# Five-pass graph network stack over a dense 5120-node adjacency matrix

A Trainium2 kernel in raw Bass, and a series of changes to it. Each change is traced through the code, then its result is given.

The first phase streams the adjacency matrix through `raw` in ten column groups; PE forms a product with `E`, transposes each block through `turned`, ACT copies it to `whole`, and SP stores it in `adj_t`. Five passes then reread `adj_t` tiles into four slots, split each into `high` and `low`, and multiply it by the split node features, sometimes for two passes at once. `Plan` is computed in Python and assigns each tile a step; PE, ACT and DVE walk the same steps and do a finished row's follow-up work at fixed delays after `end_step`. Row weighing shares `aux[1]`, two `feat_t` buffers and one `weighed` bank, while the layer norms of passes 0 and 3 use two `cen` and two `sq` buffers chosen by `r % 2`. Counting semaphores order all of this across engines, and within VectorE where one instruction needs another's result.

## The inputs

The reference program's inputs, by name, type and shape:

~~~text
x: float32 [5120, 64]
adj: float32 [5120, 5120]
L0_gnn_W_u: float32 [64, 64]
L0_gnn_diag_u: float32 [2048]
L0_gnn_par_u: float32 [2]
L0_gnn_W_i: float32 [64, 64]
L0_gnn_diag_i: float32 [3072]
L0_gnn_par_i: float32 [2]
L0_gnn_ln_gamma: float32 [64]
L0_gnn_ln_beta: float32 [64]
L2_gnn_weights: float32 [4, 64, 64]
L2_gnn_bias: float32 [64]
L3_gnn_W: float32 [64, 64]
L3_gnn_b: float32 [64]
~~~

## The kernel

This version passes the check below.

~~~python
import concourse.bass as bass
from concourse import mybir
from contextlib import ExitStack
import numpy as np
F32 = mybir.dt.float32
F32R = mybir.dt.float32r
ALU = mybir.AluOpType
ACT = mybir.ActivationFunctionType
AX = mybir.AxisListType
P = 128
N = 5120
D = 64
U = 2048
B = 512
SUB = B // P
NB = N // B
NT = N // P
HALVES = 2
HS = SUB // HALVES
PASSES = 5
SLOTS = 4
LAG = 2
OWN_BANKS = 3
EPS = 1e-5
RD = SUB * D
class Chain:
    def __init__(self, eng, sem):
        self.eng, self.sem, self.n = eng, sem, 0
    def step(self, ins):
        ins.then_inc(self.sem, 1)
        self.n += 1
        self.eng.wait_ge(self.sem, self.n)
WEIGH = [(5,), (3,), (3,), (3, 7), ()]
MAKE = [(4,), (), (2,), (2, 7, 9), ()]
SPLIT = [5, 3, 3, 10, None]
class Plan:
    def __init__(self):
        self.tiles = []
        self.step_tile = []
        self.rows = []
        self.ended = {}
        self.row_no = {}
        self.end_step = {}
        self.first_own, self.last_own, self.first_dual, self.last_dual = {}, {}, {}, {}
        self.dual_rows = []
        self.has_part = set()
        ready = {(0, m): 0 for m in range(NB)}
        turns = set()
        covered = {(0, m): set() for m in range(NB)}
        for p in range(PASSES):
            order = list(range(NB)) if p % 2 == 0 else list(range(NB))[::-1]
            cols = {m: [k for k in order if k not in covered[p, m]] for m in order}
            late = order[0] if p else None
            seq = []
            head = order[:OWN_BANKS] if p else []
            seq += [(m, k) for m in head for k in cols[m] if k != late]
            seq += [(m, k) for m in head for k in cols[m] if k == late]
            seq += [(m, k) for m in order if m not in head for k in cols[m]]
            left = {m: len(cols[m]) for m in order}
            for m in order:
                covered[p + 1, m] = set()
            for m, k in seq:
                while ready[p, k] > len(self.step_tile) or \
                        left[m] == 1 and turns & {len(self.step_tile) + d for d in WEIGH[p]}:
                    self.step_tile.append(None)
                step, n = len(self.step_tile), len(self.tiles)
                dual = p + 1 < PASSES and ready.get((p + 1, k), 1 << 30) <= step + LAG
                self.step_tile.append(n)
                self.tiles.append((p, m, k, dual))
                self.first_own.setdefault((p, m), n)
                self.last_own[p, m] = n
                if dual:
                    covered[p + 1, m].add(k)
                    if (p + 1, m) not in self.first_dual:
                        self.first_dual[p + 1, m] = n
                        self.dual_rows.append((p + 1, m))
                    self.last_dual[p + 1, m] = n
                left[m] -= 1
                if left[m] == 0:
                    turns |= {step + d for d in WEIGH[p]}
                    self.row_no[p, m] = len(self.rows)
                    self.end_step[p, m] = step
                    self.ended.setdefault(step, []).append(len(self.rows))
                    self.rows.append((p, m))
                    if SPLIT[p] is not None:
                        ready[p + 1, m] = step + SPLIT[p]
        self.tile_step = {n: s for s, n in enumerate(self.step_tile) if n is not None}
        self.steps = len(self.step_tile) + 6
        self.step_tile += [None] * 6
        turns = sorted((self.end_step[p, m] + d, self.row_no[p, m], j)
                       for (p, m) in self.rows for j, d in enumerate(WEIGH[p]))
        self.weigh_no = {(r, j): q for q, (_, r, j) in enumerate(turns)}
        self.own_no, self.dual_no, count = {}, {}, 0
        for s, n in enumerate(self.step_tile):
            if n is not None:
                count += 1
                self.own_no[n] = count
            n = self.step_tile[s - LAG] if s >= LAG else None
            if n is not None and self.tiles[n][3]:
                count += 1
                self.dual_no[n] = count
        events = sorted((self.end_step[p, m] + d, -d, self.row_no[p, m], j)
                        for (p, m) in self.rows for j, d in enumerate(MAKE[p]))
        self.made_no = {(r, j): i + 1 for i, (_, _, r, j) in enumerate(events)}
        self.part_saved_in = {}
        for i, row in enumerate(self.dual_rows):
            p, m = row
            s = max(self.tile_step[self.last_dual[row]] + LAG, self.end_step[p - 1, m]) + 2
            self.part_saved_in.setdefault(s, []).append(i)
    def used_no(self, n):
        return self.dual_no.get(n, self.own_no[n])
    def rows_at(self, step, delay, *passes):
        return [r for r in self.ended.get(step - delay, []) if self.rows[r][0] in passes]
    def turns_at(self, step, delay=0):
        return [(r, j) for r, (p, m) in enumerate(self.rows) for j, d in enumerate(WEIGH[p])
                if self.end_step[p, m] + d == step - delay]
def gnn_stack(nc, x_d, adj_d, wu_d, du_d, pu_d, wi_d, di_d, pi_d, gam_d, bet_d, w2_d, b2_d, w3_d, b3_d, out_d):
    plan = Plan()
    ctx = ExitStack()
    with ctx:
        def sb(name, shape, dt=F32, stack=ctx):
            return stack.enter_context(nc.sbuf_tensor(name, shape, dt))
        def sem(name):
            return ctx.enter_context(nc.semaphore(name))
        adj_t = nc.dram_tensor("adj_t", (NB, NB, P, SUB, B), F32, kind="Internal").ap()
        whole = [sb(f"whole{s}", [P, SUB, B]) for s in range(2)]
        high = [sb(f"high{s}", [P, SUB, B], F32R) for s in range(2)]
        low = [sb(f"low{s}", [P, SUB, B], F32R) for s in range(2)]
        X = sb("X", [P, NT, D])
        E = sb("E", [P, NT, D])
        R = sb("R", [P, NT, D])
        t_cur = sb("t_cur", [P, SUB, 2 * D], F32R)
        deg_part = sb("deg_part", [P, NT, NB])
        dis = sb("dis", [P, NT])
        diag = sb("diag", [P, NT])
        par = sb("par", [P, 4])
        total = sb("total", [P, NT])
        rstd = sb("rstd", [P, NT])
        minus_half = sb("minus_half", [P, NT])
        gam = sb("gam", [P, D])
        bet = sb("bet", [P, D])
        b2 = sb("b2", [P, D])
        b3 = sb("b3", [P, D])
        w_in = sb("w_in", [D, 2, D])
        w2 = sb("w2", [D, 4, D])
        w3 = sb("w3", [D, D])
        ident = sb("ident", [P, P])
        fold = sb("fold", [P, D])
        with ExitStack() as early:
            raw = sb("raw", [P, NB, SUB, B], F32, early)
            h_acc = sb("h_acc", [P, NB, B], F32, early)
            S = sb("S", [P, NT, D], F32, early)
            ego_t = [sb(f"ego_t{i}", [D, B], F32, early) for i in range(2)]
            sq_early = [sb(f"sq_early{i}", [P, SUB, D], F32, early) for i in range(2)]
        whole += [sb(f"whole{s}", [P, SUB, B]) for s in range(2, SLOTS)]
        high += [sb(f"high{s}", [P, SUB, B], F32R) for s in range(2, SLOTS)]
        low += [sb(f"low{s}", [P, SUB, B], F32R) for s in range(2, SLOTS)]
        part = sb("part", [P, NB, B])
        y_sb = [sb(f"y_sb{i}", [P, B]) for i in range(2)]
        feat_t = [sb(f"feat_t{i}", [D, B]) for i in range(2)]
        cen = [sb(f"cen{i}", [P, SUB, D]) for i in range(2)]
        sq = [sb(f"sq{i}", [P, SUB, D]) for i in range(2)]
        feats = [None, sb("feats1", [P, NT, 2 * D], F32R)]
        feats[0] = sb("feats0", [P, NT, 2 * D], F32R)
        out_rows = sq
        turned = [ctx.enter_context(nc.psum_tensor(f"turned{h}", [P, HS, B], F32)) for h in range(HALVES)]
        acc = [ctx.enter_context(nc.psum_tensor(f"acc{i}", [P, B], F32)) for i in range(2)]
        aux = [ctx.enter_context(nc.psum_tensor(f"aux{i}", [P, B], F32)) for i in range(2)]
        own_bank = [acc[0][:, :], acc[1][:, :], turned[0][:, 0, :]]
        dual_bank = [turned[1][:, 0, :], turned[1][:, 1, :]]
        weighed = turned[0][:, 1, 0:RD].rearrange("p (a d) -> p a d", d=D)
        aux_rows = [a[:, 0:RD].rearrange("p (a d) -> p a d", d=D) for a in aux]
        raw_in = [sem(f"raw_in{s}") for s in range(NB)]
        whole_in = [sem(f"whole_in{s}") for s in range(SLOTS)]
        stored = [sem(f"stored{s}") for s in range(2)]
        weights_in = sem("weights_in")
        vectors_in = sem("vectors_in")
        x_in = sem("x_in")
        made = sem("made")
        half_turned = sem("half_turned")
        half_copied = sem("half_copied")
        high_ready = sem("high_ready")
        low_ready = sem("low_ready")
        used = sem("used")
        deg_summed = sem("deg_summed")
        h_added = sem("h_added")
        t_done = sem("t_done")
        t_high = sem("t_high")
        t_ready = sem("t_ready")
        centred = sem("centred")
        squared = sem("squared")
        var_ready = sem("var_ready")
        pow_ready = sem("pow_ready")
        ego_ready = sem("ego_ready")
        ego_turned = sem("ego_turned")
        ego_copied = sem("ego_copied")
        ego_mult = sem("ego_mult")
        e_ready = sem("e_ready")
        h_rows = sem("h_rows")
        multiplied = sem("multiplied")
        part_saved = sem("part_saved")
        y_saved = sem("y_saved")
        y_rows = sem("y_rows")
        y_copied = sem("y_copied")
        y_read = sem("y_read")
        rows_ready = sem("rows_ready")
        upper_ready = sem("upper_ready")
        feats_ready = sem("feats_ready")
        feat_turned = sem("feat_turned")
        feat_copied = sem("feat_copied")
        feat_mult = sem("feat_mult")
        mult_read = sem("mult_read")
        deg_ready = sem("deg_ready")
        dis_ready = sem("dis_ready")
        out_ready = sem("out_ready")
        out_stored = [sem(f"out_stored{i}") for i in range(2)]
        act_step = sem("act_step")
        dve_step = sem("dve_step")
        pool_step = sem("pool_step")
        adj_v = adj_d.rearrange("(m a p) (g k) -> p m a g k", a=SUB, p=P, k=B)
        x_v = x_d.rearrange("(t p) d -> p t d", p=P)
        out_v = out_d.rearrange("(m a p) d -> p m a d", a=SUB, p=P)
        adj_t_v = adj_t.rearrange("m k p a n -> p m k (a n)")
        WEIGHTS = [(w2[:, 0, :],), (w2[:, 1, :],), (w2[:, 2, :],), (w2[:, 3, :], w3[:, :]), ()]
        SOURCE = [(E,), (R,), (E,), (R, R), ()]
        MADE = [E, R, E, E]
        LN_START = [("start", m) for m in range(NB)]
        LN_H = [x for i in range(NB + 2) for x in ((("h", i),) if i < NB else ()) + ((("x", i - 2),) if i >= 2 else ())]
        LN_PASS = [(p, m) for p, m in plan.rows if p in (0, 3)]
        LN_NO = {x: i for i, x in enumerate(LN_START + LN_H + LN_PASS)}
        def features_made(r, j):
            return NB + plan.made_no[r, j]
        def of(m):
            return slice(m * SUB, (m + 1) * SUB)
        row_shape = [P, SUB, D]
        def over_features(v):
            return v.unsqueeze(2).broadcast_to(row_shape)
        def over_nodes(v):
            return v[:, :].unsqueeze(1).broadcast_to(row_shape)
        N_STEPS = plan.steps
        DUAL_NO = {row: i for i, row in enumerate(plan.dual_rows)}
        TOTAL_TILES = NB * NB
        block = ctx.enter_context(nc.Block())
        @block.sync
        def _(sp):
            sp.dma_start(X[:, :, :], x_v).then_inc(x_in, 16)
            for m in range(NB):
                sp.dma_start(raw[:, m], adj_v[:, m, :, 0, :]).then_inc(raw_in[m], 16)
            def store(g, m):
                sp.wait_ge(half_copied, g * (NB * 2) + (2 * m + 2))
                src = whole[m % 2][:, :, :].rearrange("p a n -> p (a n)")
                dst = adj_t_v[:, m, g] if isinstance(g, int) else \
                    adj_t_v[:, m, bass.ds(g, 1), :].rearrange("p g n -> p (g n)")
                sp.dma_start(dst, src).then_inc(stored[m % 2], 16)
            for m in range(NB):
                store(0, m)
                sp.wait_ge(deg_summed, m + 1)
                sp.dma_start(raw[:, m], adj_v[:, m, :, 1, :]).then_inc(raw_in[m], 16)
            with sp.Fori(1, NB - 1) as g:
                for m in range(NB):
                    store(g, m)
                    sp.wait_ge(deg_summed, g * NB + (m + 1))
                    sp.dma_start(raw[:, m], adj_v[:, m, :, bass.ds(g + 1, 1), :].rearrange("p a g k -> p a (g k)")) \
                        .then_inc(raw_in[m], 16)
            for m in range(NB):
                store(NB - 1, m)
            for s in range(2):
                sp.wait_ge(stored[s], 16 * TOTAL_TILES // 2)
            for n, (p, m, k, dual) in enumerate(plan.tiles):
                if n >= SLOTS:
                    sp.wait_ge(low_ready, TOTAL_TILES + n - SLOTS + 1)
                elif n < 2:
                    sp.wait_ge(low_ready, TOTAL_TILES)
                sp.dma_start(whole[n % SLOTS][:, :, :].rearrange("p a n -> p (a n)"), adj_t_v[:, m, k]) \
                    .then_inc(whole_in[n % SLOTS], 16)
        @block.tensor
        def _(pe):
            def multiply(v, slot, bank, start, stop):
                for i in range(SUB):
                    for piece in (high, low):
                        last = nc.tensor.matmul(bank, v[:, i, :], piece[slot][:, i, :],
                                                start=start and i == 0 and piece is high,
                                                stop=stop and i == SUB - 1 and piece is low)
                return last
            pe.wait_ge(made, 3)
            for m in range(NB + 1):
                if m < NB:
                    pe.wait_ge(ego_ready, m + 1)
                    if m >= 1:
                        pe.wait_ge(ego_copied, m)
                    for a in range(SUB):
                        last = nc.tensor.transpose(aux[0][0:D, a * P:(a + 1) * P], S[:, m * SUB + a, :], ident[:, :])
                    last.then_inc(ego_turned, 1)
                if m >= 1:
                    r = m - 1
                    if r == 0:
                        pe.wait_ge(weights_in, 16 * 4)
                    pe.wait_ge(ego_copied, r + 1)
                    if r >= 1:
                        pe.wait_ge(e_ready, r)
                    for a in range(SUB):
                        last = nc.tensor.matmul(aux[1][:, a * D:(a + 1) * D], ego_t[r % 2][:, a * P:(a + 1) * P],
                                                w_in[:, 0 if r * B < U else 1, :], start=True, stop=True)
                    last.then_inc(ego_mult, 1)
            def turn(g, m):
                for h in range(HALVES):
                    if isinstance(g, int) and g == 0 and m == 0:
                        pass
                    else:
                        pe.wait_ge(half_copied, g * (NB * 2) + (2 * m + h - 1))
                    for b in range(HS):
                        for a in range(SUB):
                            last = nc.tensor.transpose(turned[h][:, b, a * P:(a + 1) * P],
                                                       raw[:, m, a, (h * HS + b) * P:(h * HS + b + 1) * P], ident[:, :])
                    last.then_inc(half_turned, 1)
            def group(g):
                first = isinstance(g, int)
                if first:
                    pe.wait_ge(ego_copied, NB)
                else:
                    pe.wait_ge(t_ready, g)
                for m in range(NB):
                    if first:
                        pe.wait_ge(e_ready, m + 1)
                    pe.wait_ge(raw_in[m], g * 16 + 16)
                    for a in range(SUB):
                        for b in range(SUB):
                            last = nc.tensor.matmul(aux[0][:, b * D:(b + 1) * D], raw[:, m, a, b * P:(b + 1) * P],
                                                    E[:, m * SUB + a, :], start=(m == 0 and a == 0 and b == 0),
                                                    stop=(m == NB - 1 and a == SUB - 1), skip_group_check=True)
                last.then_inc(t_done, 1)
                turn(g, 0)
                for m in range(NB):
                    if m + 1 < NB:
                        turn(g, m + 1)
                    if m == 0:
                        pe.wait_ge(t_ready, g + 1)
                    pe.wait_ge(low_ready, g * NB + (m + 1))
                    if not (first and m < 2):
                        pe.wait_ge(h_added, g * NB + (m - 1))
                    multiply(t_cur, m % 2, acc[m % 2][:, :], True, True).then_inc(used, 1)
            group(0)
            with pe.Fori(1, NB) as g:
                group(g)
            pe.wait_ge(h_added, TOTAL_TILES)
            for m in range(NB):
                if m >= 2:
                    pe.wait_ge(centred, LN_NO["h", m - 2] + 1)
                for a in range(SUB):
                    last = nc.tensor.matmul(aux[m % 2][:, a * D:(a + 1) * D], h_acc[:, m, a * P:(a + 1) * P], fold[:, :],
                                            start=True, stop=True)
                last.then_inc(h_rows, 1)
            pe.wait_ge(centred, LN_NO["h", NB - 1] + 1)
            def aux_read(pe, r):
                p = plan.rows[r][0]
                if p == 0:
                    pe.wait_ge(y_read, r + 1)
                elif p == 1:
                    pe.wait_ge(feats_ready, NB + r + 1)
                elif p in (2, 3):
                    pe.wait_ge(rows_ready, features_made(r, 0))
                else:
                    pe.wait_ge(y_read, r - 3 * NB + 1)
            for s in range(N_STEPS):
                n = plan.step_tile[s]
                if n is not None:
                    p, m, k, dual = plan.tiles[n]
                    pe.wait_ge(low_ready, TOTAL_TILES + n + 1)
                    pe.wait_ge(feats_ready, k + 1 if p == 0 else NB + plan.row_no[p - 1, k] + 1)
                    first, last_one = plan.first_own[p, m] == n, plan.last_own[p, m] == n
                    number = NB * p + (m if p % 2 == 0 else NB - 1 - m)
                    if first and number >= OWN_BANKS:
                        pe.wait_ge(y_saved, number - OWN_BANKS + 1)
                    multiply(feats[p % 2][:, of(k)], n % SLOTS, own_bank[number % OWN_BANKS], first, last_one) \
                        .then_inc(multiplied, 1)
                for r in plan.rows_at(s, 1, *range(PASSES)):
                    pe.wait_ge(y_saved, r + 1)
                    if r >= 1:
                        aux_read(pe, r - 1)
                    for a in range(SUB):
                        last = nc.tensor.matmul(aux[0][:, a * D:(a + 1) * D], y_sb[r % 2][:, a * P:(a + 1) * P],
                                                fold[:, :], start=True, stop=True)
                    last.then_inc(y_rows, 1)
                for r, j in plan.turns_at(s):
                    q, (p, m) = plan.weigh_no[r, j], plan.rows[r]
                    if p == 1:
                        pe.wait_ge(y_copied, r - NB + 1)
                    else:
                        pe.wait_ge(rows_ready, features_made(r, j))
                    if q >= 1:
                        pe.wait_ge(feat_copied, q)
                    for a in range(SUB):
                        last = nc.tensor.transpose(aux[1][0:D, a * P:(a + 1) * P], SOURCE[p][j][:, m * SUB + a, :], ident[:, :])
                    last.then_inc(feat_turned, 1)
                for r, j in plan.turns_at(s, 1):
                    q, (p, m) = plan.weigh_no[r, j], plan.rows[r]
                    pe.wait_ge(feat_copied, q + 1)
                    if q >= 1:
                        pe.wait_ge(mult_read, q)
                    for a in range(SUB):
                        last = nc.tensor.matmul(weighed[:, a, :], feat_t[q % 2][:, a * P:(a + 1) * P], WEIGHTS[p][j],
                                                start=True, stop=True)
                    last.then_inc(feat_mult, 1)
                n = plan.step_tile[s - LAG] if s >= LAG else None
                if n is not None and plan.tiles[n][3]:
                    p, m, k, _ = plan.tiles[n]
                    row = (p + 1, m)
                    i = DUAL_NO[row]
                    pe.wait_ge(feats_ready, NB + plan.row_no[p, k] + 1)
                    first, last_one = plan.first_dual[row] == n, plan.last_dual[row] == n
                    if first and i >= 2:
                        pe.wait_ge(part_saved, i - 1)
                    multiply(feats[(p + 1) % 2][:, of(k)], n % SLOTS, dual_bank[i % 2], first, last_one) \
                        .then_inc(multiplied, 1)
        @block.scalar
        def _(act):
            chain = Chain(act, act_step)
            for dst, src in ((w_in[:, 0, :], wu_d), (w_in[:, 1, :], wi_d), (w3[:, :], w3_d),
                             (w2[:, :, :], w2_d.rearrange("k i o -> i k o"))):
                act.dma_start(dst, src).then_inc(weights_in, 16)
            for dst, src in ((diag[:, 0:U // P], du_d.rearrange("(t p) -> p t", p=P)),
                             (diag[:, U // P:NT], di_d.rearrange("(t p) -> p t", p=P)),
                             (par[:, 0:2], pu_d.partition_broadcast(P)), (par[:, 2:4], pi_d.partition_broadcast(P)),
                             (gam[:, :], gam_d.partition_broadcast(P)), (bet[:, :], bet_d.partition_broadcast(P)),
                             (b2[:, :], b2_d.partition_broadcast(P)), (b3[:, :], b3_d.partition_broadcast(P))):
                act.dma_start(dst, src, allow_slow_non_contiguous=True).then_inc(vectors_in, 16)
            def square(row, v, out):
                act.wait_ge(centred, LN_NO[row] + 1)
                nc.scalar.activation(out, v, ACT.Square).then_inc(squared, 1)
            def copy_ego(m):
                act.wait_ge(ego_turned, m + 1)
                if m >= 2:
                    act.wait_ge(ego_mult, m - 1)
                nc.scalar.activation(ego_t[m % 2][:, :], aux[0][0:D, :], ACT.Copy).then_inc(ego_copied, 1)
            for m in range(NB + 2):
                if m < NB:
                    square(("start", m), R[:, of(m), :], sq_early[m % 2][:, :, :])
                if m >= 2:
                    copy_ego(m - 2)
            def copy_turned(g, m):
                for h in range(HALVES):
                    act.wait_ge(half_turned, g * (NB * 2) + (2 * m + h + 1))
                    if h == 0 and not (isinstance(g, int) and m < 2):
                        act.wait_ge(stored[m % 2], g * (16 * NB // 2) + 16 * (m // 2))
                        act.wait_ge(low_ready, g * NB + (m - 1))
                    nc.scalar.activation(whole[m % 2][:, h * HS:(h + 1) * HS, :], turned[h][:, :, :],
                                         ACT.Copy).then_inc(half_copied, 1)
            def take_high(g, m):
                act.wait_ge(half_copied, g * (NB * 2) + (2 * m + 2))
                if not (isinstance(g, int) and m < 2):
                    act.wait_ge(used, g * NB + (m - 1))
                nc.scalar.activation(high[m % 2][:, :, :], whole[m % 2][:, :, :], ACT.Copy).then_inc(high_ready, 1)
            def group(g):
                act.wait_ge(t_done, g + 1)
                if not isinstance(g, int):
                    act.wait_ge(used, g * NB)
                nc.scalar.activation(t_cur[:, :, 0:D], aux_rows[0], ACT.Copy).then_inc(t_high, 1)
                copy_turned(g, 0)
                for m in range(NB):
                    take_high(g, m)
                    if m + 1 < NB:
                        copy_turned(g, m + 1)
            group(0)
            with act.Fori(1, NB) as g:
                group(g)
            for i in range(NB + 5):
                if i < NB:
                    square(("h", i), E[:, of(i), :], sq[i % 2][:, :, :])
                if 0 <= i - 2 < NB:
                    square(("x", i - 2), E[:, of(i - 2), :], cen[i % 2][:, :, :])
                if 0 <= i - 4 < NB:
                    act.wait_ge(rows_ready, i - 4 + 1)
                    nc.scalar.activation(feats[0][:, of(i - 4), 0:D], R[:, of(i - 4), :], ACT.Copy).then_inc(upper_ready, 1)
            for s in range(N_STEPS):
                n = plan.step_tile[s]
                if n is not None:
                    slot = n % SLOTS
                    act.wait_ge(whole_in[slot], 16 * (n // SLOTS + 1))
                    if n >= SLOTS:
                        act.wait_ge(multiplied, plan.used_no(n - SLOTS))
                    nc.scalar.activation(high[slot][:, :, :], whole[slot][:, :, :], ACT.Copy).then_inc(high_ready, 1)
                for i in plan.part_saved_in.get(s, []):
                    p, m = plan.dual_rows[i]
                    act.wait_ge(multiplied, plan.dual_no[plan.last_dual[p, m]])
                    act.wait_ge(y_saved, plan.row_no[p - 1, m] + 1)
                    nc.scalar.activation(part[:, m, :], dual_bank[i % 2], ACT.Copy).then_inc(part_saved, 1)
                for r in plan.rows_at(s, 3, 1):
                    p, m = plan.rows[r]
                    act.wait_ge(y_rows, r + 1)
                    nc.scalar.activation(R[:, of(m), :], aux_rows[0], ACT.Copy).then_inc(y_copied, 1)
                    nc.scalar.activation(feats[0][:, of(m), 0:D], aux_rows[0], ACT.Copy).then_inc(upper_ready, 1)
                for r in plan.rows_at(s, 3, 0) + plan.rows_at(s, 6, 3):
                    square(plan.rows[r], cen[r % 2][:, :, :], sq[r % 2][:, :, :])
                for r in plan.rows_at(s, 5, 0) + plan.rows_at(s, 3, 2) + plan.rows_at(s, 10, 3):
                    p, m = plan.rows[r]
                    act.wait_ge(rows_ready, features_made(r, len(MAKE[p]) - 1))
                    nc.scalar.activation(feats[(p + 1) % 2][:, of(m), 0:D], MADE[p][:, of(m), :], ACT.Copy).then_inc(upper_ready, 1)
                for r, j in plan.turns_at(s, 2):
                    q = plan.weigh_no[r, j]
                    act.wait_ge(feat_turned, q + 1)
                    if q >= 2:
                        act.wait_ge(feat_mult, q - 1)
                    nc.scalar.activation(feat_t[q % 2][:, :], aux[1][0:D, :], ACT.Copy).then_inc(feat_copied, 1)
                for r in plan.rows_at(s, 4, 4):
                    p, m = plan.rows[r]
                    i = r - 4 * NB
                    act.wait_ge(out_ready, i + 1)
                    act.dma_start(out_v[:, m], out_rows[i % 2][:, :, :]).then_inc(out_stored[i % 2], 16)
            for i in range(2):
                act.wait_ge(out_stored[i], 16 * NB // 2)
        @block.vector
        def _(dve):
            chain = Chain(dve, dve_step)
            stt = nc.vector.scalar_tensor_tensor
            def centre(row, v, m, out):
                chain.step(nc.vector.tensor_reduce(total[:, of(m)], v, AX.X, ALU.add))
                stt(out, over_features(total[:, of(m)]), -1.0 / D, v, ALU.mult, ALU.add).then_inc(centred, 1)
            def variance(row, squares, m):
                dve.wait_ge(squared, LN_NO[row] + 1)
                chain.step(nc.vector.tensor_reduce(rstd[:, of(m)], squares, AX.X, ALU.add))
                nc.vector.tensor_scalar(rstd[:, of(m)], rstd[:, of(m)], 1.0 / D, EPS, ALU.mult, ALU.add).then_inc(var_ready, 1)
            def relu_norm(row, c, m, out):
                dve.wait_ge(pow_ready, LN_NO[row] + 1)
                return stt(out, c, 0.0, over_features(rstd[:, of(m)]), ALU.max, ALU.mult)
            dve.wait_ge(x_in, 16)
            for i in range(NB + 4):
                if i < NB:
                    centre(("start", i), X[:, of(i), :], i, R[:, of(i), :])
                if 0 <= i - 1 < NB:
                    variance(("start", i - 1), sq_early[(i - 1) % 2][:, :, :], i - 1)
                if 0 <= i - 2 < NB:
                    m = i - 2
                    chain.step(relu_norm(("start", m), R[:, of(m), :], m, R[:, of(m), :]))
                    if m == 0:
                        dve.wait_ge(vectors_in, 16 * 8)
                        chain.step(nc.vector.tensor_tensor(par[:, 0:1], par[:, 0:1], par[:, 1:2], ALU.mult))
                        chain.step(nc.vector.tensor_tensor(par[:, 2:3], par[:, 2:3], par[:, 3:4], ALU.mult))
                    nc.vector.tensor_tensor(S[:, of(m), :], R[:, of(m), :], over_features(diag[:, of(m)]),
                                            ALU.mult).then_inc(ego_ready, 1)
                if 0 <= i - 4 < NB:
                    m = i - 4
                    dve.wait_ge(ego_mult, m + 1)
                    stt(E[:, of(m), :], aux_rows[1], par[:, 0:1] if m * B < U else par[:, 2:3], R[:, of(m), :],
                        ALU.mult, ALU.add).then_inc(e_ready, 1)
            def group(g):
                first = isinstance(g, int)
                for m in range(NB):
                    dve.wait_ge(raw_in[m], g * 16 + 16)
                    out = deg_part[:, of(m), g] if first else \
                        deg_part[:, of(m), bass.ds(g, 1)].rearrange("p a g -> p (a g)")
                    nc.vector.tensor_reduce(out, raw[:, m], AX.X, ALU.add).then_inc(deg_summed, 1)
                dve.wait_ge(t_high, g + 1)
                nc.vector.tensor_tensor(t_cur[:, :, D:2 * D], aux_rows[0], t_cur[:, :, 0:D].bitcast(F32),
                                        ALU.subtract).then_inc(t_ready, 1)
                for m in range(NB + 1):
                    if m < NB:
                        dve.wait_ge(high_ready, g * NB + (m + 1))
                        nc.vector.tensor_tensor(low[m % 2][:, :, :], whole[m % 2][:, :, :],
                                                high[m % 2][:, :, :].bitcast(F32), ALU.subtract).then_inc(low_ready, 1)
                    if m >= 1:
                        b = m - 1
                        dve.wait_ge(used, g * NB + (b + 1))
                        if first:
                            ins = nc.vector.tensor_copy(h_acc[:, b, :], acc[b % 2][:, :])
                        else:
                            ins = nc.vector.tensor_tensor(h_acc[:, b, :], acc[b % 2][:, :], h_acc[:, b, :], ALU.add)
                        ins.then_inc(h_added, 1)
            group(0)
            with dve.Fori(1, NB) as g:
                dve.wait_ge(h_added, g * NB)
                group(g)
            dve.wait_ge(deg_summed, TOTAL_TILES)
            nc.vector.tensor_reduce(dis[:, :], deg_part[:, :, :], AX.X, ALU.add).then_inc(deg_ready, 1)
            for i in range(NB + 5):
                if i < NB:
                    dve.wait_ge(h_rows, i + 1)
                    chain.step(nc.vector.tensor_reduce(total[:, of(i)], aux_rows[i % 2], AX.X, ALU.add))
                    stt(E[:, of(i), :], over_features(total[:, of(i)]), -1.0 / D, aux_rows[i % 2],
                        ALU.mult, ALU.add).then_inc(centred, 1)
                if 0 <= i - 1 < NB:
                    variance(("h", i - 1), sq[(i - 1) % 2][:, :, :], i - 1)
                if 0 <= i - 2 < NB:
                    m = i - 2
                    dve.wait_ge(pow_ready, LN_NO["h", m] + 1)
                    e, x = E[:, of(m), :], X[:, of(m), :]
                    chain.step(nc.vector.tensor_tensor(e, e, over_features(rstd[:, of(m)]), ALU.mult))
                    chain.step(nc.vector.tensor_tensor(e, e, over_nodes(gam), ALU.mult))
                    chain.step(nc.vector.tensor_tensor(e, e, over_nodes(bet), ALU.add))
                    chain.step(nc.vector.tensor_tensor(e, e, R[:, of(m), :], ALU.add))
                    chain.step(nc.vector.tensor_tensor(x, x, e, ALU.add))
                    centre(("x", m), x, m, e)
                if 0 <= i - 3 < NB:
                    variance(("x", i - 3), cen[(i - 3) % 2][:, :, :], i - 3)
                if 0 <= i - 4 < NB:
                    m = i - 4
                    relu_norm(("x", m), E[:, of(m), :], m, R[:, of(m), :]).then_inc(rows_ready, 1)
                if 0 <= i - 5 < NB:
                    m = i - 5
                    dve.wait_ge(upper_ready, m + 1)
                    nc.vector.tensor_tensor(feats[0][:, of(m), D:2 * D], R[:, of(m), :],
                                            feats[0][:, of(m), 0:D].bitcast(F32), ALU.subtract).then_inc(feats_ready, 1)
            def take_rest(r):
                p, m = plan.rows[r]
                dve.wait_ge(upper_ready, NB + r + 1)
                nc.vector.tensor_tensor(feats[(p + 1) % 2][:, of(m), D:2 * D], MADE[p][:, of(m), :],
                                        feats[(p + 1) % 2][:, of(m), 0:D].bitcast(F32), ALU.subtract).then_inc(feats_ready, 1)
            for s in range(N_STEPS):
                n = plan.step_tile[s]
                if n is not None:
                    slot = n % SLOTS
                    dve.wait_ge(high_ready, TOTAL_TILES + n + 1)
                    nc.vector.tensor_tensor(low[slot][:, :, :], whole[slot][:, :, :], high[slot][:, :, :].bitcast(F32),
                                            ALU.subtract).then_inc(low_ready, 1)
                for r in plan.rows_at(s, 10, 3):
                    take_rest(r)
                for r in plan.rows_at(s, 9, 3):
                    p, m = plan.rows[r]
                    dve.wait_ge(feat_mult, plan.weigh_no[r, 1] + 1)
                    g = E[:, of(m), :]
                    nc.vector.tensor_tensor(g, weighed, over_nodes(b3), ALU.add).then_inc(mult_read, 1)
                    dve.wait_ge(mult_read, plan.weigh_no[r, 1] + 1)
                    dve.wait_ge(dis_ready, 1)
                    nc.vector.tensor_tensor(g, g, over_features(dis[:, of(m)]), ALU.mult).then_inc(rows_ready, 1)
                for r in plan.rows_at(s, 7, 3):
                    p, m = plan.rows[r]
                    relu_norm((p, m), cen[r % 2][:, :, :], m, R[:, of(m), :]).then_inc(rows_ready, 1)
                for r in plan.rows_at(s, 6, 3):
                    variance(plan.rows[r], sq[r % 2][:, :, :], plan.rows[r][1])
                for r, j in plan.turns_at(s, 2):
                    p, m = plan.rows[r]
                    if j == 0:
                        q = plan.weigh_no[r, j]
                        dve.wait_ge(feat_mult, q + 1)
                        nc.vector.tensor_tensor(X[:, of(m), :], weighed, X[:, of(m), :], ALU.add).then_inc(mult_read, 1)
                        dve.wait_ge(mult_read, q + 1)
                        if p == 3:
                            centre((p, m), X[:, of(m), :], m, cen[r % 2][:, :, :])
                for r in plan.rows_at(s, 5, 0):
                    take_rest(r)
                for r in plan.rows_at(s, 4, 0):
                    p, m = plan.rows[r]
                    relu_norm((p, m), cen[r % 2][:, :, :], m, E[:, of(m), :]).then_inc(rows_ready, 1)
                    chain.step(nc.vector.tensor_tensor(X[:, of(m), :], X[:, of(m), :], over_nodes(b2), ALU.add))
                for r in plan.rows_at(s, 3, 0):
                    variance(plan.rows[r], sq[r % 2][:, :, :], plan.rows[r][1])
                for r in plan.rows_at(s, 3, 1):
                    m = plan.rows[r][1]
                    dve.wait_ge(upper_ready, NB + r + 1)
                    nc.vector.tensor_tensor(feats[0][:, of(m), D:2 * D], aux_rows[0],
                                            feats[0][:, of(m), 0:D].bitcast(F32), ALU.subtract).then_inc(feats_ready, 1)
                for r in plan.rows_at(s, 3, 2):
                    take_rest(r)
                for r in plan.rows_at(s, 2, *range(PASSES)):
                    p, m = plan.rows[r]
                    if p == 1:
                        continue
                    dve.wait_ge(y_rows, r + 1)
                    if p == 0:
                        x = X[:, of(m), :]
                        nc.vector.tensor_tensor(x, aux_rows[0], x, ALU.add).then_inc(y_read, 1)
                        dve.wait_ge(y_read, r + 1)
                        centre((p, m), x, m, cen[r % 2][:, :, :])
                    elif p in (2, 3):
                        v = E if p == 2 else R
                        stt(v[:, of(m), :], aux_rows[0], 2.0, v[:, of(m), :], ALU.mult, ALU.subtract).then_inc(rows_ready, 1)
                    else:
                        i = r - 4 * NB
                        o = cen[r % 2][:, :, :]
                        nc.vector.tensor_tensor(o, aux_rows[0], E[:, of(m), :], ALU.add).then_inc(y_read, 1)
                        dve.wait_ge(y_read, NB + i + 1)
                        chain.step(stt(o, o, 0.0, over_features(dis[:, of(m)]), ALU.max, ALU.mult))
                        if i >= 2:
                            dve.wait_ge(out_stored[i % 2], 16 * (i // 2))
                        nc.vector.tensor_tensor(out_rows[i % 2][:, :, :], o, X[:, of(m), :], ALU.add).then_inc(out_ready, 1)
                for r in plan.rows_at(s, 1, *range(PASSES)):
                    p, m = plan.rows[r]
                    dve.wait_ge(multiplied, plan.own_no[plan.last_own[p, m]])
                    if r >= 2:
                        dve.wait_ge(y_rows, r - 1)
                    if (p, m) in DUAL_NO:
                        dve.wait_ge(part_saved, DUAL_NO[p, m] + 1)
                        ins = nc.vector.tensor_tensor(y_sb[r % 2][:, :], own_bank[r % OWN_BANKS], part[:, m, :], ALU.add)
                    else:
                        ins = nc.vector.tensor_copy(y_sb[r % 2][:, :], own_bank[r % OWN_BANKS])
                    ins.then_inc(y_saved, 1)
        @block.gpsimd
        def _(pool):
            op = nc.gpsimd
            chain = Chain(pool, pool_step)
            chain.step(op.memset(minus_half[:, :], -0.5))
            chain.step(op.memset(ident[:, :], 0.0))
            chain.step(op.memset(fold[:, :], 0.0))
            op.affine_select(out=ident[:, :], in_=ident[:, :], compare_op=ALU.not_equal, fill=1.0, base=0,
                             pattern=[[-1, P]], channel_multiplier=1).then_inc(made, 1)
            op.affine_select(out=fold[:, :], in_=fold[:, :], compare_op=ALU.not_equal, fill=1.0, base=0,
                             pattern=[[-1, D]], channel_multiplier=1).then_inc(made, 1)
            pool.wait_ge(made, 2)
            op.affine_select(out=fold[:, :], in_=fold[:, :], compare_op=ALU.not_equal, fill=1.0, base=-D,
                             pattern=[[-1, D]], channel_multiplier=1).then_inc(made, 1)
            def raise_variances(rows):
                for row in rows:
                    pool.wait_ge(var_ready, LN_NO[row] + 1)
                    v = rstd[:, of(row[1])]
                    op.tensor_tensor(v, v, minus_half[:, 0:SUB], ALU.pow).then_inc(pow_ready, 1)
            raise_variances(LN_START)
            raise_variances(LN_H)
            pool.wait_ge(deg_ready, 1)
            chain.step(op.tensor_scalar(dis[:, :], dis[:, :], 1.0, None, ALU.add))
            chain.step(op.tensor_scalar(diag[:, :], dis[:, :], 0.0, None, ALU.is_equal))
            chain.step(op.tensor_tensor(dis[:, :], dis[:, :], diag[:, :], ALU.add))
            chain.step(op.tensor_tensor(dis[:, :], dis[:, :], minus_half[:, :], ALU.pow))
            chain.step(op.tensor_scalar(diag[:, :], diag[:, :], -1.0, 1.0, ALU.mult, ALU.add))
            op.tensor_tensor(dis[:, :], dis[:, :], diag[:, :], ALU.mult).then_inc(dis_ready, 1)
            raise_variances(LN_PASS)
_INS = ['x', 'adj', 'L0_gnn_W_u', 'L0_gnn_diag_u', 'L0_gnn_par_u', 'L0_gnn_W_i', 'L0_gnn_diag_i', 'L0_gnn_par_i',
        'L0_gnn_ln_gamma', 'L0_gnn_ln_beta', 'L2_gnn_weights', 'L2_gnn_bias', 'L3_gnn_W', 'L3_gnn_b']
def kernel(**inputs):
    import numpy as _np
    import concourse.bacc as _bacc
    from concourse import mybir as _mybir
    from concourse.bass_utils import run_bass_kernel_spmd as _run
    nc = _bacc.Bacc("TRN2", target_bir_lowering=False, num_devices=1)
    arrays, args = {}, []
    for name in _INS:
        a = _np.ascontiguousarray(inputs[name])
        arrays[f"in_{name}_dram"] = a
        args.append(nc.dram_tensor(f"in_{name}_dram", a.shape, _mybir.dt.from_np(a.dtype), kind="ExternalInput").ap())
    out = nc.dram_tensor("out_dram", (N, D), _mybir.dt.float32, kind="ExternalOutput").ap()
    gnn_stack(nc, *args, out)
    r = _run(nc, [arrays], core_ids=[0])
    return r.results[0]["out_dram"]
~~~

## The check

Each version is built for the chip and then run in the instruction-level simulator with its race detector on. The run must end, and the outputs must be finite and agree with the reference within bounds. A version can fail by a data race (a PSUM bank conflict among them), a semaphore race, a deadlock, NaN or inf, wrong values, a read of memory that it has not written, or a refusal by the build. The simulator fills memory that was never written with NaN and refuses most reads of bytes that still belong to an earlier tile.

## Change 1, to the kernel above

~~~diff
--- before.py
+++ after.py
@@ -45,7 +45,6 @@
         self.dual_rows = []
         self.has_part = set()
         ready = {(0, m): 0 for m in range(NB)}
-        turns = set()
         covered = {(0, m): set() for m in range(NB)}
         for p in range(PASSES):
             order = list(range(NB)) if p % 2 == 0 else list(range(NB))[::-1]
@@ -60,8 +59,7 @@
             for m in order:
                 covered[p + 1, m] = set()
             for m, k in seq:
-                while ready[p, k] > len(self.step_tile) or \
-                        left[m] == 1 and turns & {len(self.step_tile) + d for d in WEIGH[p]}:
+                while ready[p, k] > len(self.step_tile):
                     self.step_tile.append(None)
                 step, n = len(self.step_tile), len(self.tiles)
                 dual = p + 1 < PASSES and ready.get((p + 1, k), 1 << 30) <= step + LAG
@@ -77,7 +75,6 @@
                     self.last_dual[p + 1, m] = n
                 left[m] -= 1
                 if left[m] == 0:
-                    turns |= {step + d for d in WEIGH[p]}
                     self.row_no[p, m] = len(self.rows)
                     self.end_step[p, m] = step
                     self.ended.setdefault(step, []).append(len(self.rows))
@@ -616,7 +613,7 @@
                 for r in plan.rows_at(s, 9, 3):
                     p, m = plan.rows[r]
                     dve.wait_ge(feat_mult, plan.weigh_no[r, 1] + 1)
-                    g = E[:, of(m), :]
+                    g = cen[r % 2][:, :, :]
                     nc.vector.tensor_tensor(g, weighed, over_nodes(b3), ALU.add).then_inc(mult_read, 1)
                     dve.wait_ge(mult_read, plan.weigh_no[r, 1] + 1)
                     dve.wait_ge(dis_ready, 1)
~~~

The change removes the `turns` set with which `Plan` keeps two weighings out of one step, and points `g` at `cen[r % 2]` for both instructions of the pass-3 bias and scaling. Two things are to be checked: whether the `feat_copied` and `mult_read` waits can be met under every step assignment `Plan` now makes, and whether `E` holds the scaled rows when `MADE[3]` is read.

Without `turns`, pass 3 ends rows 30, 31, 32 and 33 (m = 9, 8, 7, 6) at steps 217, 218, 219 and 223. `WEIGH[3]` is `(3, 7)`, so 219 + 7 and 223 + 3 both give 226, and PE's second transposes there need a `feat_copied` that ACT issues in step 228, behind row 31's scaling. DVE comes to that scaling in step 227, and it needs a matmul PE holds after those transposes. This circle closes in step 227.

`MADE[3]` is `E`, while both instructions write `cen[r % 2]`, so the copies read the rows that pass 2 left in `E`. That harms values, which are compared only at the end.

DVE passes step 226 first. `rows_at(s, 9, 3)` gives row 30, whose scaling writes `cen[0]`; then `rows_at(s, 7, 3)` gives row 32, whose `relu_norm` reads `cen[0]` after waiting on `pow_ready` alone, raised from its step-225 variance. `mult_read` covers only the addition. The Trainium skill's VectorE page says a same-engine read after write needs a semaphore, so these race.

Verdict: it fails with a data race.

Result: the version failed with a data race.

~~~text
RaceCondition: Single-core race (core 0)
READ(cen0) without proper synchronization with prior op WRITE(cen0) which is DVE instruction #956, but this READ is only synchronized with DVE instructions through #955.
Prior Instruction I-11308 : DVE TensorTensor wait:S[dis_ready]>=1 out=[dt.float32@cen0_set:[[256, 128], [1, 256]]] in=[dt.float32@cen0_set:[[256, 128], [1, 256]], dt.float32@dis_set+36:[[40, 128], [1, 4], [0, 64]]] op=AluOpType.mult  update:S[rows_ready]++1
[cut]
~~~

## Change 2, to the kernel above

~~~diff
--- before.py
+++ after.py
@@ -616,11 +616,11 @@
                 for r in plan.rows_at(s, 9, 3):
                     p, m = plan.rows[r]
                     dve.wait_ge(feat_mult, plan.weigh_no[r, 1] + 1)
-                    g = E[:, of(m), :]
+                    g = cen[r % 2][:, :, :]
                     nc.vector.tensor_tensor(g, weighed, over_nodes(b3), ALU.add).then_inc(mult_read, 1)
                     dve.wait_ge(mult_read, plan.weigh_no[r, 1] + 1)
                     dve.wait_ge(dis_ready, 1)
-                    nc.vector.tensor_tensor(g, g, over_features(dis[:, of(m)]), ALU.mult).then_inc(rows_ready, 1)
+                    nc.vector.tensor_tensor(E[:, of(m), :], g, over_features(dis[:, of(m)]), ALU.mult).then_inc(rows_ready, 1)
                 for r in plan.rows_at(s, 7, 3):
                     p, m = plan.rows[r]
                     relu_norm((p, m), cen[r % 2][:, :, :], m, R[:, of(m), :]).then_inc(rows_ready, 1)
~~~

The change puts the pass-3 sum of `weighed` and `b3` in `cen[r % 2]`, and has the scaling by `dis` read it there and write `E[:, of(m), :]`. Two things are to be checked: whether `cen[r % 2]` holds no centred rows still to be read at that step, and whether `E` holds the scaled rows before `rows_ready` releases their readers.

Pass 3 ends rows 30, 31 and 32 (m = 9, 8, 7) at steps 217, 218 and 219, because their `k == late` tiles stand back to back. Rows 30 and 32 share `cen[0]`. DVE centres row 32 there in step 224, ACT squares it, and the variance of step 225 waits for `squared`. In step 226, `rows_at(s, 9, 3)` gives row 30, whose addition writes `weighed` plus `b3` into `cen[0]`; `rows_at(s, 7, 3)` then gives row 32, whose `relu_norm` still has to read its centred rows.

The scaling writes `E[:, of(m), :]` and carries the `rows_ready` increment itself. ACT waits for `features_made(r, 2)` before copying `E`, so this place holds.

The first place decides. The `mult_read` wait completes the addition before `relu_norm`, so the accesses are ordered, but row 32 normalises row 30's bias sum with its own `rstd`. The wrong `R` is weighed by `w3`, enters `E` for m = 7, and pass 4 carries it into the output.

Verdict: it gives wrong values.

Result: the version gave wrong values.

~~~text
output 0 (5120, 64): relative error 4.306e-02 (under 2e-2 is asked for); farthest at (3725, 45): 3.418578624725342 for 5.589109420776367
~~~

## Change 3, to the kernel above

This one passes the check and is taken as given; a later change starts from it.

~~~diff
--- before.py
+++ after.py
@@ -620,7 +620,7 @@
                     nc.vector.tensor_tensor(g, weighed, over_nodes(b3), ALU.add).then_inc(mult_read, 1)
                     dve.wait_ge(mult_read, plan.weigh_no[r, 1] + 1)
                     dve.wait_ge(dis_ready, 1)
-                    nc.vector.tensor_tensor(g, g, over_features(dis[:, of(m)]), ALU.mult).then_inc(rows_ready, 1)
+                    nc.vector.tensor_tensor(E[:, of(m), :], g, over_features(dis[:, of(m)]), ALU.mult).then_inc(rows_ready, 1)
                 for r in plan.rows_at(s, 7, 3):
                     p, m = plan.rows[r]
                     relu_norm((p, m), cen[r % 2][:, :, :], m, R[:, of(m), :]).then_inc(rows_ready, 1)
~~~

## Change 4, on top of change 3

~~~diff
--- before.py
+++ after.py
@@ -45,7 +45,6 @@
         self.dual_rows = []
         self.has_part = set()
         ready = {(0, m): 0 for m in range(NB)}
-        turns = set()
         covered = {(0, m): set() for m in range(NB)}
         for p in range(PASSES):
             order = list(range(NB)) if p % 2 == 0 else list(range(NB))[::-1]
@@ -60,8 +59,7 @@
             for m in order:
                 covered[p + 1, m] = set()
             for m, k in seq:
-                while ready[p, k] > len(self.step_tile) or \
-                        left[m] == 1 and turns & {len(self.step_tile) + d for d in WEIGH[p]}:
+                while ready[p, k] > len(self.step_tile):
                     self.step_tile.append(None)
                 step, n = len(self.step_tile), len(self.tiles)
                 dual = p + 1 < PASSES and ready.get((p + 1, k), 1 << 30) <= step + LAG
@@ -77,7 +75,6 @@
                     self.last_dual[p + 1, m] = n
                 left[m] -= 1
                 if left[m] == 0:
-                    turns |= {step + d for d in WEIGH[p]}
                     self.row_no[p, m] = len(self.rows)
                     self.end_step[p, m] = step
                     self.ended.setdefault(step, []).append(len(self.rows))
@@ -616,7 +613,7 @@
                 for r in plan.rows_at(s, 9, 3):
                     p, m = plan.rows[r]
                     dve.wait_ge(feat_mult, plan.weigh_no[r, 1] + 1)
-                    g = E[:, of(m), :]
+                    g = cen[r % 2][:, :, :]
                     nc.vector.tensor_tensor(g, weighed, over_nodes(b3), ALU.add).then_inc(mult_read, 1)
                     dve.wait_ge(mult_read, plan.weigh_no[r, 1] + 1)
                     dve.wait_ge(dis_ready, 1)
~~~

The change removes the `turns` set that keeps weighings of different rows out of one step, and holds the pass-3 bias sum in `cen[r % 2]` before the scaling writes `E`. Two things are to be checked: whether `cen[r % 2]` is free of rows still to be read when `g` is written, and whether the `feat_copied` and `mult_read` waits can be met under the new step assignment.

Rows 30, 31, 32 of pass 3 end at steps 217, 218, 219. In DVE step 226 row 30's addition writes `cen[0]`, and row 32's `relu_norm` reads its centred rows from there afterwards. Those rows are lost. The `mult_read` wait orders the accesses, so only values suffer, and they are compared after the run ends.

Row 33 takes its four tiles in steps 220 to 223. Its first weighing falls in 223 + 3 = 226, as does row 32's second, 219 + 7; they are numbers 36 and 35. In step 226 PE issues the transposes of 35, then waits for `feat_copied` 36 before those of 36. ACT copies 35 in step 228, below `rows_at(s, 10, 3)`, where row 31 waits for the `rows_ready` of its scaling. DVE's step 227 holds that scaling behind `feat_mult` 35, raised by the matmul of weighing 34. PE issues that matmul in step 226 under `turns_at(s, 1)`, below the blocked transposes. PE, ACT and DVE wait on one another for ever.

Verdict: it deadlocks.

Result: the version deadlocked.

~~~text
DeadlockException: Deadlock detected!
simulate(): machine quiescent with 22 timeline(s) still parked — deadlock:
  core 0 I-11316: parked on SemWait { wait: SyncWait { sync_type: semaphore, id: 151, ant_name: Some("feat_mult"), wait_mode: sem_ge_imm, wait_value: Some(35), wait_reg: None }, receive_overhead_ns: 7 }
  core 0 I-11318: parked on DeviceAcquire { device: Engine { engine: DVE, component: WAIT_STAGE }, role: OTHER, parts: DeviceParts { mask: 65535, mode: 0 } }
  core 0 I-11937: parked on SemWait { wait: SyncWait { sync_type: semaphore, id: 132, ant_name: Some("var_ready"), wait_mode: sem_ge_imm, wait_value: Some(44), wait_reg: None }, receive_overhead_ns: 35 }
  core 0 I-11939: parked on DeviceAcquire { device: Engine { engine: Pool, component: WAIT_STAGE }, role: OTHER, parts: DeviceParts { mask: 65535, mode: 0 } }
[cut]
~~~

## Change 5, to the kernel above

~~~diff
--- before.py
+++ after.py
@@ -252,16 +252,18 @@
                 dst = adj_t_v[:, m, g] if isinstance(g, int) else \
                     adj_t_v[:, m, bass.ds(g, 1), :].rearrange("p g n -> p (g n)")
                 sp.dma_start(dst, src).then_inc(stored[m % 2], 16)
-            for m in range(NB):
-                store(0, m)
-                sp.wait_ge(deg_summed, m + 1)
-                sp.dma_start(raw[:, m], adj_v[:, m, :, 1, :]).then_inc(raw_in[m], 16)
-            with sp.Fori(1, NB - 1) as g:
+            def load_next(g, m):
+                sp.wait_ge(deg_summed, g * NB + (m + 1))
+                src = adj_v[:, m, :, g + 1, :] if isinstance(g, int) else \
+                    adj_v[:, m, :, bass.ds(g + 1, 1), :].rearrange("p a g k -> p a (g k)")
+                sp.dma_start(raw[:, m], src).then_inc(raw_in[m], 16)
+            def group(g):
                 for m in range(NB):
                     store(g, m)
-                    sp.wait_ge(deg_summed, g * NB + (m + 1))
-                    sp.dma_start(raw[:, m], adj_v[:, m, :, bass.ds(g + 1, 1), :].rearrange("p a g k -> p a (g k)")) \
-                        .then_inc(raw_in[m], 16)
+                    load_next(g, m)
+            group(0)
+            with sp.Fori(1, NB - 1) as g:
+                group(g)
             for m in range(NB):
                 store(NB - 1, m)
             for s in range(2):
~~~

The change moves the sync engine's reload of `raw` into `load_next`, and its loop over `m` into a `group` function called for 0 and inside `Fori`. Two things are to be checked: whether `load_next` gives the right `adj_v` slice and `deg_summed` count for integer and loop `g` alike, and whether `raw[:, m]` is reloaded only after its tensor and vector engine readers finish.

`group(0)` passes the integer 0, so `load_next` waits for `deg_summed` m + 1 and takes `adj_v[:, m, :, 1, :]`. In `Fori(1, NB - 1)` `g` runs from 1 to 8; the wait is 10g + m + 1 and the source is column block g + 1 through `bass.ds(g + 1, 1)`, folded by `p a g k -> p a (g k)` to the 4 × 512 shape of `raw[:, m]`. Blocks 1 to 9 are loaded once each, and the last loop stores block 9.

DVE raises `deg_summed` on the reduction of each (g, m), in that order, so 10g + m + 1 covers its read. `store(g, m)` stands before `load_next(g, m)` and waits for `half_copied` 20g + 2m + 2, ACT's copies of both halves. Those follow `half_turned`, carried by PE's last transpose of each half of `raw[:, m]`. The products with `E` precede these transposes, and the Trainium skill's TensorE page states that matmuls complete in program order. PE has finished as well.

Verdict: it passes the check.

Result: the version passed the check.
